# A change to a kernel

A Trainium2 kernel in raw Bass. Each change is traced through the code before it is run; then its result is given, and at the end why.

## The inputs

From the reference program:

~~~python
kernel_name = 'mk_prb_d1_jaxref_r8_9a3f7e'
_drawn_inputs = setup_inputs
def setup_inputs(seed: int=0):
    np.random.seed(seed)
    _w = jnp.asarray
    def _L0_attn_setup():
        import jax, jax.numpy as jnp
        import numpy as np
        B, S, E, H = (4, 256, 128, 16)
        D = E // H
        def _split_heads(x):
            b, s, _ = x.shape
            return x.reshape(b, s, H, D).transpose(0, 2, 1, 3)
        key = jax.random.key(seed)
        ks = jax.random.split(key, 6)
        scale = 1.0 / np.sqrt(E)
        return {'inputs': jax.random.normal(ks[0], (B, S, E), dtype=jnp.float32), 'Wq': jax.random.normal(ks[1], (E, E), dtype=jnp.float32) * scale, 'bq': jnp.zeros((E,), dtype=jnp.float32), 'Wk': jax.random.normal(ks[2], (E, E), dtype=jnp.float32) * scale, 'bk': jnp.zeros((E,), dtype=jnp.float32), 'Wv': jax.random.normal(ks[3], (E, E), dtype=jnp.float32) * scale, 'bv': jnp.zeros((E,), dtype=jnp.float32), 'Wo': jax.random.normal(ks[4], (E, E), dtype=jnp.float32) * scale, 'bo': jnp.zeros((E,), dtype=jnp.float32)}
    _L0_attn_in = _L0_attn_setup()
    def _L0_ffn_setup():
        import jax, jax.numpy as jnp
        import numpy as np
        TOP_K = 2
        key = jax.random.key(seed)
        k0, k1, k2, k3, k4 = jax.random.split(key, 5)
        B, S, D, H, E = (4, 256, 128, 256, 8)
        x = jax.random.normal(k0, (B, S, D), dtype=jnp.float32)
        router_w = jax.random.normal(k1, (E, D), dtype=jnp.float32) * D ** (-0.5)
        w_gate = jax.random.normal(k2, (E, D, H), dtype=jnp.float32) * D ** (-0.5)
        w_up = jax.random.normal(k3, (E, D, H), dtype=jnp.float32) * D ** (-0.5)
        w_down = jax.random.normal(k4, (E, H, D), dtype=jnp.float32) * H ** (-0.5)
        return {'x': x, 'router_w': router_w, 'w_gate': w_gate, 'w_up': w_up, 'w_down': w_down}
    _L0_ffn_in = _L0_ffn_setup()
    _d = {'L0_attn_inputs': _L0_attn_in['inputs'], 'L0_attn_Wq': _L0_attn_in['Wq'], 'L0_attn_bq': _L0_attn_in['bq'], 'L0_attn_Wk': _L0_attn_in['Wk'], 'L0_attn_bk': _L0_attn_in['bk'], 'L0_attn_Wv': _L0_attn_in['Wv'], 'L0_attn_bv': _L0_attn_in['bv'], 'L0_attn_Wo': _L0_attn_in['Wo'], 'L0_attn_bo': _L0_attn_in['bo'], 'L0_ffn_router_w': _L0_ffn_in['router_w'], 'L0_ffn_w_gate': _L0_ffn_in['w_gate'], 'L0_ffn_w_up': _L0_ffn_in['w_up'], 'L0_ffn_w_down': _L0_ffn_in['w_down']}
    _x0 = _d['L0_attn_inputs']
    _d['L0_attn_inputs'] = jax.random.normal(jax.random.fold_in(jax.random.key(seed), 1), (4, 1024, 128), dtype=_x0.dtype)
    del _x0
    return _d
def setup_inputs(seed=0):
    import zlib
    import numpy as np
    out = dict(_drawn_inputs(seed))
    spreads = {'L0_attn_bq': (0.0, 0.8),
     'L0_attn_bk': (0.0, 0.8),
     'L0_attn_bv': (0.0, 0.1),
     'L0_attn_bo': (0.0, 0.1)}
    factors = {}
    for name, (base, spread) in spreads.items():
        noise = np.random.default_rng([zlib.crc32(name.encode()), seed]).standard_normal(out[name].shape)
        drawn = base * np.exp(spread * noise) if base else spread * noise
        out[name] = jnp.asarray(drawn.astype(out[name].dtype))
    for name, factor in factors.items():
        out[name] = (out[name] * factor).astype(out[name].dtype)
    return out
~~~

## The kernel

This version passes the check below. Parts that the changes do not touch are left out, as marked.

~~~python
from contextlib import ExitStack
import numpy as np
import concourse.bass as bass
from concourse import mybir
F32 = mybir.dt.float32
BF16 = mybir.dt.bfloat16
ALU = mybir.AluOpType
ACT = mybir.ActivationFunctionType
AX = mybir.AxisListType
P = 128
B, S, E = 4, 1024, 128
H = 16
D = E // H
NE = 8
F = 256
T = B * S
NT = T // P
CH = 512
NC = T // CH
TPC = CH // P
HG = 4
NG = B * H // HG
NH = 2 * NG
KT = S // P
PARTS = 3
ROWS = PARTS * PARTS * D
SHIFT = 96
KX = SHIFT
KS = SHIFT + PARTS
NBUF = 3
SCALE = float(np.float32(1.0) / np.sqrt(np.float32(D)))
EPS = 1e-5
BIG = 1.7e38
TILES = 2 * NT + NE
BREAK = NH - 6
LOADS = 16 * (PARTS + PARTS * PARTS)
def build(nc, x, Wq, bq, Wk, bk, Wv, bv, Wo, bo, router_w, w_gate, w_up, w_down, out):
    ctx = ExitStack()
    with ctx:
        ctx.enter_context(nc.allow_non_contiguous_dma(reason="bias columns"))
        def sb(name, shape, dt=F32):
            return ctx.enter_context(nc.sbuf_tensor(name, shape, dt))
        def sem(name):
            return ctx.enter_context(nc.semaphore(name))
        def dram(name, shape, dt):
            return nc.dram_tensor(name, shape, dt).ap()
# ... lines 47 to 58 left out
        probs = sb("probs", [P, 2, HG, CH])
# ... lines 60 to 73 left out
        before = sb("before", [P, P], BF16)
# ... lines 75 to 83 left out
        counts = sb("counts", [P, 6, NE])
# ... lines 85 to 87 left out
        tile_expert = sb("tile_expert", [P, TILES], mybir.dt.int32)
# ... lines 89 to 104 left out
        vx = [sb(f"vx{s}", [P, KT, HG, 32]) for s in range(NBUF)]
# ... lines 106 to 111 left out
        def late_tile(s, k):
            return late[s][:, k * CH:(k + 1) * CH]
        ps = ctx.enter_context(nc.psum_tensor("ps", [P, 8, CH], F32))
# ... lines 115 to 117 left out
        def sems(name, n=2):
            return [sem(f"{name}{k}") for k in range(n)]
# ... lines 120 to 131 left out
        scores_ready, exp_done, pv_done = sem("scores_ready"), sem("exp_done"), sem("pv_done")
# ... lines 133 to 137 left out
        xgT_ready, gu_ready, silu_ready, hid_ready, hid_T, hidT_ready, down_done, result_ready, result_out = (
            sems(n) for n in ("xgT_ready", "gu_ready", "silu_ready", "hid_ready", "hid_T", "hidT_ready", "down_done",
                              "result_ready", "result_out"))
        a_staged, a_T, a_sb, a_proj, a_sum, y_ready = (sems(n) for n in (
            "a_staged", "a_T", "a_sb", "a_proj", "a_sum", "y_ready"))
        x2_in, x2_ready, y_out = sems("x2_in"), sems("x2_ready"), sems("y_out")
        def past(eng, s, k, unit=1):
            if type(k) is not int or k > 0:
                eng.wait_ge(s, unit * k)
        def over_pairs(eng, pair):
            pair(0)
            with eng.Fori(1, NC // 2) as i:
                pair(i)
        def over_tiles(eng, tile):
            for k in range(4):
                tile(0, k)
            with eng.Fori(1, TILES // 4 - 1) as i:
                for k in range(4):
                    tile(i, k)
            for k in range(4):
                tile(TILES // 4 - 1, k)
        def exists(i, k):
            return type(i) is not int or 0 <= 4 * i + k < TILES
        def used(i, k, slots=2):
            return 4 // slots * i + k // slots
        def group(i, c):
            return 3 * i + c // 2
        def buf(c):
            return (c // 2) % NBUF
        def turn(i, c):
            return i + c // 2 // NBUF
        def over_halves(eng, step, experts=None):
            for c in range(2):
                step(0, c, c)
            with eng.Fori(0, (BREAK - 2) // 6) as i:
                for c in range(2, 8):
                    step(i, c, None)
            if experts:
                experts()
            for c in range(BREAK, NH):
                step(0, c, c)
        block = ctx.enter_context(nc.Block())
        @block.sync
        def _(sp):
# ... lines 182 to 198 left out
            sp.dma_start(slots_dram.rearrange("(p a c) e -> p a (c e)", p=P, c=8),
                         zeros.rearrange("p (a n) -> p a n", a=1).broadcast_to([P, TILES // 8, 8 * E])).then_inc(zeros_stored, 16)
            for e in range(NE):
                sp.dma_start(w_gu[:, e, 0, :], w_gate[e]).then_inc(ffn_in, 16)
# ... lines 203 to 212 left out
            def load_group(g, s):
                k_src = parts_dram[1].rearrange("b g a k (d h) t -> (b g) (k d) a (h t)", h=HG)[bass.ds(g, 1)] \
                    .rearrange("g r a t -> (g r) a t")
                for copy in range(PARTS):
                    r = copy * PARTS * D
                    sp.dma_start(k_sb[s][r:r + PARTS * D].rearrange("r a h t -> r a (h t)"), k_src).then_inc(qk_in[s], 16)
                for part in range(PARTS):
                    q_src = parts_dram[0].rearrange("b g a k (d h) t -> (b g) k d a (h t)", h=HG)[bass.ds(g, 1), part] \
                        .rearrange("g r a t -> (g r) a t")
                    for copy in range(PARTS):
                        r = (part * PARTS + copy) * D
                        sp.dma_start(q_sb[s][r:r + D].rearrange("r a h t -> r a (h t)"), q_src).then_inc(qk_in[s], 16)
# ... lines 225 to 227 left out
            def shift_rows(i, c):
                n = 6 * i + c
                sp.wait_ge(m_split, n + 1)
                sp.dma_start(shift_dram[c % 2].rearrange("k a t -> a k t"), m_parts[:, c % 2]).then_inc(m_stored, 16)
                sp.wait_ge(m_stored, 16 * n + 16)
                sp.dma_start(q_sb[buf(c)][SHIFT:SHIFT + PARTS, c % 2].rearrange("r h q -> r (h q)"),
                               shift_dram[c % 2].rearrange("k a t -> k (a t)")).then_inc(m_in, 16)
            sp.wait_ge(qk_in[0], LOADS)
            shift_rows(0, 0)
            def step(i, c, n):
                if c % 2 == 0 and c >= 2 and (n is None or n + 4 < NH):
                    if c >= 4:
                        for z in range(2):
                            sp.wait_ge(late_stored[z], 16 * PARTS * (NC - 2))
                    sp.wait_ge(scores_ready, 8 * KT * group(i, c))
                    load_group(group(i, c + 4), buf(c + 4))
                if n is None or n + 1 < NH:
                    shift_rows(i, c + 1)
            def experts():
                def load(i, k):
                    sp.dma_start(xg[:, k % 4, :], slots_dram[bass.ds((4 * i + k) * P, P), :]).then_inc(xg_in[k % 4], 16)
                def tile(i, k):
                    if exists(i, k + 4):
                        sp.wait_ge(xg_T[k], used(i, k, 4) + 1)
                        load(i, k + 4)
                    if exists(i, k - 4):
                        store(i, k - 4)
                def store(i, k):
                    sp.wait_ge(result_ready[k % 2], used(i, k) + 1)
                    sp.dma_start(results_dram[bass.ds((4 * i + k) * P, P), :], result[:, k % 2, :]).then_inc(result_out[k % 2], 16)
                sp.wait_ge(scattered, 16 * 2 * NT)
                for k in range(4):
                    load(0, k)
                over_tiles(sp, tile)
                for k in range(4):
                    store(TILES // 4 - 1, k)
            over_halves(sp, step, experts)
            sp.wait_ge(attn_ready, NH)
            def load_x(c, s):
                sp.dma_start(late_tile(s, 3).rearrange("p (q e) -> p q e", e=E),
                             x_c[bass.ds(c, 1)].rearrange("c p q e -> (c p) q e")).then_inc(x2_in[s], 16)
            def store_y(c, s):
                sp.dma_start(out_c[bass.ds(c, 1)].rearrange("c p q e -> (c p) q e"),
                             late_tile(2, s).rearrange("p (q e) -> p q e", e=E)).then_inc(y_out[s], 16)
            for s in range(2):
# ... lines 273 to 284 left out
        def _(pool):
# ... lines 286 to 298 left out
            pool.wait_ge(rows_const, k)
            pool.iota(steps_i[:, :], [[1, TILES]], base=0, channel_multiplier=0).then_inc(steps_ready, 1)
            pool.memset(before[:, :], 1.0).then_inc(before_step, 1)
            pool.wait_ge(before_step, 1)
            pool.affine_select(out=before[:, :], in_=before[:, :], compare_op=ALU.is_ge, fill=0.0, base=-1,
                               pattern=[[1, P]], channel_multiplier=-1).then_inc(before_step, 1)
            def split(c, z, m, stored):
                pool.wait_ge(qk_ready[z], c + 1)
                if stored:
                    pool.wait_ge(*stored)
                f, r = qk_f[:, z, c * CH:(c + 1) * CH], rest[:, 1, :]
                for k in range(PARTS):
                    src = f if k == 0 else r
# ... lines 312 to 320 left out
            for c in range(2):
                split(c, 1, c, (first_stored[1], 16 * PARTS) if c else None)
            m = 2
            for c in range(2, NC):
# ... lines 325 to 333 left out
            for k in range(2):
                for n in range(NT):
                    pool.indirect_dma_start(out=slots_dram, out_offset=bass.IndirectOffsetOnAxis(ap=slot[:, k, n:n + 1], axis=0),
                                            in_=x_all[:, n, :], in_offset=None).then_inc(scattered, 16)
            for s in range(2):
                pool.wait_ge(result_out[s], 16 * TILES // 2)
            pool.wait_ge(scattered, 16 * 2 * NT)
            for k in range(2):
                for n in range(NT):
                    pool.indirect_dma_start(out=picked[k][:, n, :], out_offset=None, in_=results_dram,
                                            in_offset=bass.IndirectOffsetOnAxis(ap=slot[:, k, n:n + 1], axis=0)).then_inc(picked_in, 16)
            pool.wait_ge(picked_in, 16 * 2 * NT)
            for k in range(2):
# ... lines 347 to 354 left out
        def _(act):
# ... lines 356 to 359 left out
            def pair(i):
                for s in range(2):
                    act.wait_ge(xn_T[s], i + 1)
                    past(act, v_ps[s], i)
                    act.activation(xnT_st[:, s, :], ps[:, s, :], ACT.Copy).then_inc(xnT_ready[s], 1)
                for s in range(2):
                    for z in range(2):
                        c = 2 * i + s
                        act.wait_ge(qk_ps[z], c + 1)
                        act.activation(qk_f[:, z, bass.ds(c * CH, CH)], ps[:, 6 + z, :], ACT.Identity, bias=bqk[:, z:z + 1],
                                       scale=SCALE if z == 0 else 1.0).then_inc(qk_ready[z], 1)
            act.wait_ge(const_step, NE + 4)
            over_pairs(act, pair)
            act.wait_ge(gexp_in, 1)
            act.activation(gm[:, 2], gm[:, 1], ACT.Exp).then_inc(gexp_out, 1)
            act.wait_ge(routed, 1)
            act.wait_ge(zeros_stored, 16)
            def step(i, c, n):
                for kt in range(KT):
                    u = KT * (6 * i + c) + kt
                    for h in range(HG):
                        act.wait_ge(scores_ready, 4 * u + h + 1)
                        if h == 0 and (n is None or u >= 2):
                            act.wait_ge(pv_done, u - 1)
                        act.activation(probs[:, kt % 2, h], ps[:, h % 2, :], ACT.Exp).then_inc(exp_done, 1)
                    if kt == 0 and (n is None or n >= 1):
                        evacuate(i, c - 1)
            def evacuate(i, c):
                n = 6 * i + c
                act.wait_ge(pv_done, KT * n + KT)
                act.activation(oT[:, c % 2, :], ps[:, 6, :], ACT.Copy).then_inc(o_out, 1)
            def experts():
                def tile(i, k):
                    s = k % 2
                    act.wait_ge(gu_ready[s], used(i, k) + 1)
                    past(act, hid_ready[s], used(i, k))
                    act.activation(silu[:, s, :], ps[:, s, 0:F], ACT.Silu).then_inc(silu_ready[s], 1)
                    if exists(i, k - 1):
                        turn_hidden(i, k - 1)
                def turn_hidden(i, k):
                    s = k % 2
                    act.wait_ge(hid_T[s], used(i, k) + 1)
                    past(act, down_done[s], used(i, k))
                    act.activation(hidT[:, s, :], ps[:, 2 + s, 0:F], ACT.Copy).then_inc(hidT_ready[s], 1)
                over_tiles(act, tile)
                turn_hidden(TILES // 4 - 1, 3)
            over_halves(act, step, experts)
            evacuate(0, NH - 1)
            def pair(i):
                for s in range(2):
                    act.wait_ge(a_T[s], i + 1)
                    past(act, a_proj[s], i)
                    act.activation(late_tile(s, 1), ps[:, s, :], ACT.Copy).then_inc(a_sb[s], 1)
            over_pairs(act, pair)
        @block.vector
        def _(dve):
            step_no = [0]
            def then(ins):
                step_no[0] += 1
                ins.then_inc(mom_step, 1)
                dve.wait_ge(mom_step, step_no[0])
            dve.memset(zeros, 0.0).then_inc(zeros_ready, 1)
            dve.memset(ones[:, :], 1.0)
            dve.memset(ones_f[:, :], 1.0)
            dve.memset(rank[:, :], 0.0).then_inc(const_step, 1)
            dve.wait_ge(const_step, 1)
            for e in range(NE):
                dve.memset(rank[:, e:e + 1], float(NE - e)).then_inc(const_step, 1)
            for g in range(NBUF):
                dve.memset(vx[g][:, :, :, D:D + 1], 1.0)
                dve.memset(vx[g][:, :, :, D + 1:32], 0.0).then_inc(vx_const, 1)
            for k in range(4):
                dve.wait_ge(x_in[k], 16)
                with dve.Fori(k * NT // 4, (k + 1) * NT // 4) as n:
                    dve.bn_stats(stats[:, bass.ds(n, 1), :].rearrange("p a s -> p (a s)"),
                                 x_all[:, bass.ds(n, 1), :].rearrange("p a e -> p (a e)")).then_inc(stat_done, 1)
            dve.wait_ge(stat_done, NT)
            mean_e, m2_e, mean_o, m2_o = (stats[:, :, k] for k in (1, 2, 4, 5))
            then(dve.tensor_tensor(mom[:, 0, :], mean_e, mean_o, ALU.add))
            then(dve.tensor_scalar(mom[:, 0, :], mom[:, 0, :], 0.5, None, ALU.mult))
            then(dve.tensor_tensor(mom[:, 1, :], mean_e, mean_o, ALU.subtract))
            then(dve.scalar_tensor_tensor(mom[:, 1, :], mom[:, 1, :], 0.25, mom[:, 1, :], ALU.mult, ALU.mult))
            then(dve.tensor_tensor(mom[:, 2, :], m2_e, m2_o, ALU.add))
            then(dve.scalar_tensor_tensor(mom[:, 2, :], mom[:, 2, :], 1.0 / E, mom[:, 1, :], ALU.mult, ALU.add))
            dve.tensor_scalar(mom[:, 3, :], mom[:, 2, :], EPS, None, ALU.add).then_inc(var_ready, 1)
            dve.wait_ge(std_ready, 1)
            then(dve.reciprocal(mom[:, 1, :], mom[:, 4, :]))
# ... lines 447 to 450 left out
            dve.wait_ge(small_in, 16 * (3 + 2 * HG * D))
            dve.tensor_scalar(bqk[:, 0:1], bq_in[:, :], SCALE, None, ALU.mult).then_inc(const_step, 1)
            def pair(i):
                for s in range(2):
                    past(dve, xn_T[s], i)
                    c = 2 * i + s
                    for j in range(TPC):
                        n = c * TPC + j
                        ins = dve.tensor_scalar(xn[:, s, j, :], x_all[:, bass.ds(n, 1), :].rearrange("p a e -> p (a e)"),
                                                mom[:, 0, bass.ds(n, 1)], mom[:, 1, bass.ds(n, 1)],
                                                ALU.subtract, ALU.mult)
                    ins.then_inc(xn_ready[s], 1)
                    dve.wait_ge(xn_ready[s], i + 1)
                    dve.tensor_scalar(x_all[:, bass.ds(c * TPC, TPC), :], xn[:, s], 1.0, None, ALU.mult).then_inc(xn_kept[s], 1)
                for s in range(2):
                    c = 2 * i + s
                    dve.wait_ge(v_ps[s], i + 1)
                    dve.tensor_tensor(v_all[:, bass.ds(i, 1), :, s * TPC:(s + 1) * TPC, :]
                                      .rearrange("p b g k c -> p (b k) g c"),
                                      ps[:, 2 + s, :].rearrange("p (k g c) -> p k g c", k=TPC, g=HG),
                                      bv_row[:, :].rearrange("p (a g c) -> p a g c", a=1, g=HG)
                                      .broadcast_to([P, TPC, HG, HG * D]), ALU.add)
                    dve.tensor_copy(lg[:, bass.ds(c * TPC, TPC), :],
                                    ps[:, 4 + s, 0:TPC * NE].rearrange("p (j e) -> p j e", e=NE)).then_inc(v_ready[s], 1)
            over_pairs(dve, pair)
            for c in range(2):
                dve.wait_ge(qk_ready[0], c + 1)
                if c:
                    dve.wait_ge(first_stored[0], 16 * PARTS)
                f, r = qk_f[:, 0, c * CH:(c + 1) * CH], rest[:, 0, :]
                for k in range(PARTS):
                    src = f if k == 0 else r
# ... lines 483 to 490 left out
            def fill_v(g, s):
                dve.tensor_scalar(vx[s][:, :, :, 0:D],
                                  v_all[:, :, :, :, :].rearrange("p b g k (h d) -> p (b g) k h d", d=D)[:, bass.ds(g, 1)]
                                  .rearrange("p a k h d -> p (a k) h d"), 1.0, None, ALU.mult).then_inc(vx_ready, 1)
            for s in range(2):
                dve.wait_ge(v_ready[s], NC // 2)
# ... lines 497 to 502 left out
            def bc(v):
                return v.rearrange("p (n a) -> p n a", a=1).broadcast_to([P, NT, NE])
            def largest(logits, k):
                then(dve.tensor_reduce(gm[:, 0, k, :], logits, AX.X, ALU.max))
                then(dve.tensor_tensor(gt[:, 0], logits, bc(gm[:, 0, k, :]), ALU.is_equal))
                then(dve.tensor_tensor(gt[:, 0], gt[:, 0], rank_bc, ALU.mult))
                then(dve.tensor_reduce(gm[:, 7, k, :], gt[:, 0], AX.X, ALU.max))
                then(dve.tensor_tensor(gt[:, 1 + k], rank_bc, bc(gm[:, 7, k, :]), ALU.is_equal))
# ... lines 511 to 515 left out
            dve.wait_ge(gexp_out, 1)
            then(dve.tensor_scalar(gm[:, 3], gm[:, 2], 1.0, None, ALU.add))
            then(dve.reciprocal(gm[:, 4], gm[:, 3]))
            then(dve.tensor_tensor(gm[:, 5, 0, :], gm[:, 4, 0, :], gm[:, 4, 1, :], ALU.add))
            then(dve.tensor_scalar(gm[:, 5, 0, :], gm[:, 5, 0, :], 1e-10, None, ALU.add))
            then(dve.reciprocal(gm[:, 5, 1, :], gm[:, 5, 0, :]))
            for k in range(2):
# ... lines 523 to 532 left out
            last = slot_map[:, 0, :, NT - 1:NT].rearrange("p e n -> p (e n)")
            then(dve.tensor_tensor(counts[:, 0, :], last, first, ALU.subtract))
            dve.wait_ge(steps_ready, 1)
            then(dve.tensor_copy(steps[:, :], steps_i[:, :]))
            then(dve.tensor_scalar(counts[:, 1, :], counts[:, 0, :], 1.0 / P, None, ALU.mult))
            then(dve.tensor_tensor(over[:, :, :], counts[:, 1, :].rearrange("p (e a) -> p e a", a=1).broadcast_to([P, NE, NT]),
                                   steps[:, 0:NT].rearrange("p (a n) -> p a n", a=1).broadcast_to([P, NE, NT]), ALU.is_gt))
            then(dve.tensor_reduce(counts[:, 2, :], over[:, :, :], AX.X, ALU.add))
            then(dve.tensor_tensor_scan(counts[:, 3, :], ones_f[:, 0:NE], counts[:, 2, :], 0.0, ALU.mult, ALU.add))
            then(dve.tensor_tensor(counts[:, 4, :], counts[:, 3, :], counts[:, 2, :], ALU.subtract))
            then(dve.scalar_tensor_tensor(counts[:, 5, :], counts[:, 4, :], float(P), first, ALU.mult, ALU.subtract))
            then(dve.tensor_tensor(slot_map[:, 1], slot_map[:, 1],
                                   counts[:, 5, :].rearrange("p (e a) -> p e a", a=1).broadcast_to([P, NE, NT]), ALU.add))
            then(dve.tensor_tensor(slot_map[:, 1], slot_map[:, 1], in_tile, ALU.add))
            for k in range(2):
# ... lines 548 to 550 left out
            then(dve.tensor_tensor(tile_e[:, :, 0:NE - 1],
                                   counts[:, 3, 0:NE - 1].rearrange("p (a e) -> p a e", a=1).broadcast_to([P, TILES, NE - 1]),
                                   steps[:, :].rearrange("p (t a) -> p t a", a=1).broadcast_to([P, TILES, NE - 1]), ALU.is_le))
            then(dve.tensor_reduce(tile_f[:, :], tile_e[:, :, 0:NE - 1], AX.X, ALU.add))
            dve.tensor_copy(tile_expert[:, :], tile_f[:, :]).then_inc(routed, 1)
            def maxima(i, c, kt, reused=True):
                n = 6 * i + c
                if kt == 0 and reused:
                    dve.wait_ge(m_T, n - 1)
                for r in (2 * kt, 2 * kt + 1):
                    dve.wait_ge(x_ready, 16 * n + r + 1)
                    dve.tensor_reduce(mneg[:, c % 2, r:r + 1], ps[:, 2 + 2 * (r % 2):4 + 2 * (r % 2), :], AX.XY, ALU.max,
                                      negate=True).then_inc(max_done, 1)
# ... lines 564 to 578 left out
            def divide(i, c):
                n = 6 * i + c
                o = ps[:, 7, :].rearrange("p (a c) -> p a c", c=32)
                dve.wait_ge(o_T, n + 1)
                dve.reciprocal(recip[:, c % 2, :], o[:, :, D:D + 1].rearrange("p a c -> p (a c)")).then_inc(recip_ready, 1)
                dve.wait_ge(recip_ready, n + 1)
                dve.tensor_tensor(attn_all[:, bass.ds(n, 1), :, :].rearrange("p n q (h d) -> p (n q h) d", d=D),
                                  o[:, :, 0:D],
                                  recip[:, c % 2, :].rearrange("p (a c) -> p a c", c=1).broadcast_to([P, HG * TPC, D]),
                                  ALU.mult).then_inc(attn_ready, 1)
            for c in range(2):
                for kt in range(KT):
                    maxima(0, c, kt, False)
            split_max(0, 0, False)
            def step(i, c, n):
                if c % 2 == 0 and c >= 2 and (n is None or n + 4 < NH):
                    dve.wait_ge(pv_done, 2 * KT * group(i, c))
                    fill_v(group(i, c + 4), buf(c + 4))
                if n is None and c == 4:
                    dve.wait_ge(split_late[0], NC - 2)
                for kt in range(KT):
                    if n is None or n + 2 < NH:
                        maxima(i, c + 2, kt)
                    if kt == 3 and (n is None or n + 1 < NH):
                        split_max(i, c + 1, n is None or n >= 1)
                    if kt == 6 and (n is None or n >= 1):
                        divide(i, c - 1)
            def experts():
                def tile(i, k):
                    s = k % 2
                    if exists(i, k + 2):
                        take(i, k + 2)
                    dve.wait_ge(silu_ready[s], used(i, k) + 1)
                    past(dve, hid_T[s], used(i, k))
                    dve.tensor_tensor(hid[:, s, :], silu[:, s, :], ps[:, s, F:2 * F], ALU.mult).then_inc(hid_ready[s], 1)
                    if exists(i, k - 2):
                        give(i, k - 2)
                def take(i, k):
                    s = k % 2
                    dve.wait_ge(xg_T[k % 4], used(i, k, 4) + 1)
                    past(dve, gu_ready[s], used(i, k))
                    dve.tensor_copy(xgT[:, s, :], ps[:, 7, 0:P]).then_inc(xgT_ready[s], 1)
                def give(i, k):
                    s = k % 2
                    dve.wait_ge(down_done[s], used(i, k) + 1)
                    past(dve, result_out[s], used(i, k), 16)
                    dve.tensor_copy(result[:, s, :], ps[:, 4 + s, 0:E]).then_inc(result_ready[s], 1)
                take(0, 0)
                take(0, 1)
                over_tiles(dve, tile)
                give(TILES // 4 - 1, 2)
                give(TILES // 4 - 1, 3)
            over_halves(dve, step, experts)
            divide(0, NH - 1)
            dve.wait_ge(attn_ready, NH)
            def pair(i):
                for s in range(2):
                    past(dve, a_T[s], i)
                    for q in range(TPC):
                        ins = dve.tensor_scalar(late_tile(s, 0)[:, q * E:(q + 1) * E].rearrange("p (g c) -> p g c", g=HG),
                                              qk_f[:, 0, :].rearrange("p (b g a q c) -> p b a q g c", b=B, g=HG, a=2, q=TPC)
                                              [:, bass.ds(i, 1), s, q].rearrange("p b g c -> p (b g) c"), 1.0, None, ALU.mult)
                    ins.then_inc(a_staged[s], 1)
                    dve.wait_ge(x2_in[s], 16 * i + 16)
                    past(dve, y_ready[s], i)
                    dve.tensor_tensor(late_tile(s, 2).rearrange("p (q e) -> p q e", e=E),
                                      late_tile(s, 3).rearrange("p (q e) -> p q e", e=E),
                                      x_all[:, bass.ds((2 * i + s) * TPC, TPC), :], ALU.add).then_inc(a_sum[s], 1)
                for s in range(2):
                    dve.wait_ge(a_proj[s], i + 1)
                    dve.wait_ge(a_sum[s], i + 1)
                    past(dve, y_out[s], i, 16)
                    dve.tensor_tensor(late_tile(2, s), ps[:, 2 + s, :], late_tile(s, 2), ALU.add).then_inc(y_ready[s], 1)
            dve.wait_ge(mixed_step, 4)
            over_pairs(dve, pair)
        @block.tensor
        def _(pe):
# ... lines 656 to 661 left out
            def pair(i):
                for s in range(2):
                    pe.wait_ge(xn_ready[s], i + 1)
                    past(pe, xnT_ready[s], i)
                    for j in range(TPC):
                        mm = pe.transpose(ps[:, s, j * P:(j + 1) * P], xn[:, s, j, :], ident[:, :])
                    mm.then_inc(xn_T[s], 1)
                for s in range(2):
                    pe.wait_ge(xnT_ready[s], i + 1)
                    for z in range(2):
                        past(pe, qk_ready[z], 2 * i + s)
                        pe.matmul(ps[:, 6 + z, :], wqk[:, z, :], xnT_st[:, s, :], start=True, stop=True).then_inc(qk_ps[z], 1)
                    past(pe, v_ready[s], i)
                    for j in range(TPC):
                        tok = xnT_st[:, s, j * P:(j + 1) * P]
                        pe.matmul(ps[:, 4 + s, j * NE:(j + 1) * NE], tok, rwT[:, :], start=True, stop=True)
                        mm = pe.matmul(ps[:, 2 + s, j * E:(j + 1) * E], tok, wv[:, :], start=True, stop=True)
                    mm.then_inc(v_ps[s], 1)
            over_pairs(pe, pair)
            pe.wait_ge(chosen_ready, 1)
# ... lines 682 to 692 left out
            def maxima(i, c, r):
                n, s = 6 * i + c, buf(c)
                if r == 0 and c % 2 == 0:
                    pe.wait_ge(qk_in[s], LOADS * (turn(i, c) + 1))
                h, q = r // TPC, r % TPC
                if c >= 1 or r >= 2:
                    pe.wait_ge(max_done, 16 * n + r - 1)
                for half in range(2):
                    mm = pe.matmul(ps[:, 2 + 2 * (r % 2) + half, :], q_sb[s][0:KX, c % 2, h, q * P:(q + 1) * P],
                                   k_sb[s][0:KX, half, h, :], start=True, stop=True)
                mm.then_inc(x_ready, 1)
            def turn_max(i, c, first):
                n = 6 * i + c
                pe.wait_ge(max_done, 16 * n + 16)
                if not first:
                    pe.wait_ge(attn_ready, n - 2)
                pe.transpose(ps[0:HG * TPC, 7, 0:P], mneg[:, c % 2, :], ident[:, :]).then_inc(m_T, 1)
            def turn_output(i, c):
                n = 6 * i + c
                pe.wait_ge(o_out, n + 1)
                if type(n) is int and n >= NH - 2:
                    pe.wait_ge(attn_ready, n)
                else:
                    pe.wait_ge(m_read, n + 3)
                for q in range(TPC):
                    mm = pe.transpose(ps[:, 7, q * P:(q + 1) * P], oT[:, c % 2, q * P:(q + 1) * P], ident[:, :])
                mm.then_inc(o_T, 1)
            def scores(i, c, kt, h, first):
                n, s = 6 * i + c, buf(c)
                if kt == 0 and h == 0:
                    pe.wait_ge(m_in, 16 * n + 16)
                if not first:
                    pe.wait_ge(exp_done, 4 * (KT * n + kt) + h - 1)
                pe.matmul(ps[:, h % 2, :], k_sb[s][0:KS, kt // 4, h, kt % 4 * P:(kt % 4 + 1) * P],
                          q_sb[s][0:KS, c % 2, h, :], start=True, stop=True).then_inc(scores_ready, 1)
            def weigh(i, c, kt):
                n, s = 6 * i + c, buf(c)
                pe.wait_ge(exp_done, 4 * (KT * n + kt) + 4)
                if kt == 0:
                    if c >= 1:
                        pe.wait_ge(o_out, n)
                    if c % 2 == 0:
                        pe.wait_ge(vx_ready, group(i, c) + 1)
                for h in range(HG):
                    mm = pe.matmul(ps[32 * h:32 * h + 32, 6, :], vx[s][:, kt, h, :], probs[:, kt % 2, h, :],
                                   start=(kt == 0), stop=(kt == KT - 1))
                mm.then_inc(pv_done, 1)
            for c in range(2):
                for kt in range(KT):
                    for r in (2 * kt, 2 * kt + 1):
                        maxima(0, c, r)
            turn_max(0, 0, True)
            def step(i, c, n):
                for kt in range(KT):
                    scores(i, c, kt, 0, n == 0 and kt == 0)
                    if n is None or n + 2 < NH:
                        maxima(i, c + 2, 2 * kt)
                    scores(i, c, kt, 1, n == 0 and kt == 0)
                    if kt >= 1:
                        weigh(i, c, kt - 1)
                    elif n is None or n >= 1:
                        weigh(i, c - 1, KT - 1)
                    scores(i, c, kt, 2, False)
                    if n is None or n + 2 < NH:
                        maxima(i, c + 2, 2 * kt + 1)
                    scores(i, c, kt, 3, False)
                    if kt == 2 and (n is None or n + 1 < NH):
                        turn_max(i, c + 1, n is not None and n < 2)
                    if kt == 5 and (n is None or n >= 1):
                        turn_output(i, c - 1)
            def experts():
                pe.wait_ge(ffn_in, 16 * (2 * NE + 1))
                pe.wait_ge(exp_done, 4 * KT * BREAK)
                pe.wait_ge(max_done, 16 * (BREAK + 2))
                pe.wait_ge(attn_ready, BREAK - 1)
                pe.wait_ge(m_read, BREAK + 1)
                def expert(i, k):
                    return pe.value_load(tile_expert[0:1, bass.ds(4 * i + k, 1)], min_val=0, max_val=NE - 1)
                def take(i, k):
                    pe.wait_ge(xg_in[k % 4], 16 * (used(i, k, 4) + 1))
                    if exists(i, k - 1):
                        pe.wait_ge(xgT_ready[(k - 1) % 2], used(i, k - 1) + 1)
                    pe.transpose(ps[:, 7, 0:P], xg[:, k % 4, :], ident[:, :]).then_inc(xg_T[k % 4], 1)
                def turn_hidden(i, k):
                    s = k % 2
                    pe.wait_ge(hid_ready[s], used(i, k) + 1)
                    past(pe, hidT_ready[s], used(i, k))
                    for f in range(F // P):
                        mm = pe.transpose(ps[:, 2 + s, f * P:(f + 1) * P], hid[:, s, f * P:(f + 1) * P], ident[:, :])
                    mm.then_inc(hid_T[s], 1)
                def down(i, k):
                    s, e = k % 2, expert(i, k)
                    pe.wait_ge(hidT_ready[s], used(i, k) + 1)
                    past(pe, result_ready[s], used(i, k))
                    for f in range(F // P):
                        mm = pe.matmul(ps[:, 4 + s, 0:E], hidT[:, s, f * P:(f + 1) * P],
                                       w_dn[:, bass.ds(e, 1), f].rearrange("p e d -> p (e d)"),
                                       start=(f == 0), stop=(f == F // P - 1))
                    mm.then_inc(down_done[s], 1)
                def tile(i, k):
                    s, e = k % 2, expert(i, k)
                    pe.wait_ge(xgT_ready[s], used(i, k) + 1)
                    past(pe, hid_ready[s], used(i, k))
                    pe.matmul(ps[:, s, :], xgT[:, s, :], w_gu[:, bass.ds(e, 1)].rearrange("p e a f -> p (e a f)"),
                              start=True, stop=True).then_inc(gu_ready[s], 1)
                    if exists(i, k + 2):
                        take(i, k + 2)
                    if exists(i, k - 1):
                        turn_hidden(i, k - 1)
                    if exists(i, k - 2):
                        down(i, k - 2)
                take(0, 0)
                take(0, 1)
                over_tiles(pe, tile)
                turn_hidden(TILES // 4 - 1, 3)
                down(TILES // 4 - 1, 2)
                down(TILES // 4 - 1, 3)
                for s in range(2):
                    pe.wait_ge(result_ready[s], TILES // 2)
            over_halves(pe, step, experts)
            weigh(0, NH - 1, KT - 1)
            turn_output(0, NH - 1)
            def pair(i):
                for s in range(2):
                    pe.wait_ge(a_staged[s], i + 1)
                    past(pe, a_sb[s], i)
                    for q in range(TPC):
                        mm = pe.transpose(ps[:, s, q * P:(q + 1) * P], late_tile(s, 0)[:, q * P:(q + 1) * P], ident[:, :])
                    mm.then_inc(a_T[s], 1)
                for s in range(2):
                    pe.wait_ge(a_sb[s], i + 1)
                    past(pe, y_ready[s], i)
                    for q in range(TPC):
                        mm = pe.matmul(ps[:, 2 + s, q * E:(q + 1) * E], late_tile(s, 1)[:, q * P:(q + 1) * P], wo[:, :],
                                       start=True, stop=True)
                    mm.then_inc(a_proj[s], 1)
            over_pairs(pe, pair)
_INS = ["L0_attn_inputs", "L0_attn_Wq", "L0_attn_bq", "L0_attn_Wk", "L0_attn_bk", "L0_attn_Wv", "L0_attn_bv",
        "L0_attn_Wo", "L0_attn_bo", "L0_ffn_router_w", "L0_ffn_w_gate", "L0_ffn_w_up", "L0_ffn_w_down"]
def kernel(**inputs):
    import concourse.bacc as bacc
    from concourse.bass_utils import run_bass_kernel_spmd
    nc = bacc.Bacc("TRN2", target_bir_lowering=False, num_devices=1)
    arrays, args = {}, []
    for name in _INS:
        a = np.ascontiguousarray(inputs[name])
        arrays[name] = a
        args.append(nc.dram_tensor(name, a.shape, mybir.dt.from_np(a.dtype), kind="ExternalInput").ap())
    y = nc.dram_tensor("y", (B, S, E), F32, kind="ExternalOutput").ap()
    build(nc, *args, y)
    return run_bass_kernel_spmd(nc, [arrays], core_ids=[0]).results[0]["y"]
~~~

## The check

Each version is built for the chip and then run in the instruction-level simulator with its race detector on. The run must end, and the outputs must be finite and agree with the reference within bounds. A version can fail by a data race, a semaphore race, a deadlock, NaN or inf, wrong values, a read of memory that it has not written, or a refusal by the build. The simulator fills memory that was never written with NaN and refuses most reads of bytes that still belong to an earlier tile.

## Change 1, to the kernel above

~~~diff
--- before.py
+++ after.py
@@ -392,14 +392,12 @@
                 def tile(i, k):
                     s = k % 2
                     act.wait_ge(gu_ready[s], used(i, k) + 1)
-                    past(act, hid_ready[s], used(i, k))
                     act.activation(silu[:, s, :], ps[:, s, 0:F], ACT.Silu).then_inc(silu_ready[s], 1)
                     if exists(i, k - 1):
                         turn_hidden(i, k - 1)
                 def turn_hidden(i, k):
                     s = k % 2
                     act.wait_ge(hid_T[s], used(i, k) + 1)
-                    past(act, down_done[s], used(i, k))
                     act.activation(hidT[:, s, :], ps[:, 2 + s, 0:F], ACT.Copy).then_inc(hidT_ready[s], 1)
                 over_tiles(act, tile)
                 turn_hidden(TILES // 4 - 1, 3)
@@ -609,14 +607,12 @@
                     if exists(i, k + 2):
                         take(i, k + 2)
                     dve.wait_ge(silu_ready[s], used(i, k) + 1)
-                    past(dve, hid_T[s], used(i, k))
                     dve.tensor_tensor(hid[:, s, :], silu[:, s, :], ps[:, s, F:2 * F], ALU.mult).then_inc(hid_ready[s], 1)
                     if exists(i, k - 2):
                         give(i, k - 2)
                 def take(i, k):
                     s = k % 2
                     dve.wait_ge(xg_T[k % 4], used(i, k, 4) + 1)
-                    past(dve, gu_ready[s], used(i, k))
                     dve.tensor_copy(xgT[:, s, :], ps[:, 7, 0:P]).then_inc(xgT_ready[s], 1)
                 def give(i, k):
                     s = k % 2
@@ -725,37 +721,43 @@
                     pe.wait_ge(exp_done, 4 * (KT * n + kt) + h - 1)
                 pe.matmul(ps[:, h % 2, :], k_sb[s][0:KS, kt // 4, h, kt % 4 * P:(kt % 4 + 1) * P],
                           q_sb[s][0:KS, c % 2, h, :], start=True, stop=True).then_inc(scores_ready, 1)
-            def weigh(i, c, kt):
+            def weigh(i, c, kt, half):
                 n, s = 6 * i + c, buf(c)
-                pe.wait_ge(exp_done, 4 * (KT * n + kt) + 4)
-                if kt == 0:
+                if half == 0:
+                    pe.wait_ge(exp_done, 4 * (KT * n + kt) + 4)
+                if kt == 0 and half == 0:
                     if c >= 1:
                         pe.wait_ge(o_out, n)
                     if c % 2 == 0:
                         pe.wait_ge(vx_ready, group(i, c) + 1)
                 for h in range(HG):
-                    mm = pe.matmul(ps[32 * h:32 * h + 32, 6, :], vx[s][:, kt, h, :], probs[:, kt % 2, h, :],
-                                   start=(kt == 0), stop=(kt == KT - 1))
-                mm.then_inc(pv_done, 1)
+                    mm = pe.matmul(ps[32 * h:32 * h + 32, 6, half * CH // 2:(half + 1) * CH // 2], vx[s][:, kt, h, :],
+                                   probs[:, kt % 2, h, half * CH // 2:(half + 1) * CH // 2],
+                                   start=(kt == 0 and half == 0), stop=(kt == KT - 1 and half == 1))
+                if half == 1:
+                    mm.then_inc(pv_done, 1)
             for c in range(2):
                 for kt in range(KT):
                     for r in (2 * kt, 2 * kt + 1):
                         maxima(0, c, r)
             turn_max(0, 0, True)
+            def weigh_before(i, c, kt, half, n):
+                if kt >= 1:
+                    weigh(i, c, kt - 1, half)
+                elif n is None or n >= 1:
+                    weigh(i, c - 1, KT - 1, half)
             def step(i, c, n):
                 for kt in range(KT):
                     scores(i, c, kt, 0, n == 0 and kt == 0)
                     if n is None or n + 2 < NH:
                         maxima(i, c + 2, 2 * kt)
                     scores(i, c, kt, 1, n == 0 and kt == 0)
-                    if kt >= 1:
-                        weigh(i, c, kt - 1)
-                    elif n is None or n >= 1:
-                        weigh(i, c - 1, KT - 1)
+                    weigh_before(i, c, kt, 0, n)
                     scores(i, c, kt, 2, False)
                     if n is None or n + 2 < NH:
                         maxima(i, c + 2, 2 * kt + 1)
                     scores(i, c, kt, 3, False)
+                    weigh_before(i, c, kt, 1, n)
                     if kt == 2 and (n is None or n + 1 < NH):
                         turn_max(i, c + 1, n is not None and n < 2)
                     if kt == 5 and (n is None or n >= 1):
@@ -767,7 +769,9 @@
                 pe.wait_ge(attn_ready, BREAK - 1)
                 pe.wait_ge(m_read, BREAK + 1)
                 def expert(i, k):
-                    return pe.value_load(tile_expert[0:1, bass.ds(4 * i + k, 1)], min_val=0, max_val=NE - 1)
+                    return nc.values_load(tile_expert[0:1, bass.ds(4 * i + k, 1)], engines=[mybir.EngineType.PE],
+                                          min_val=0, max_val=NE - 1,
+                                          skip_runtime_bounds_check_because="it counts how many of seven ends are passed")
                 def take(i, k):
                     pe.wait_ge(xg_in[k % 4], 16 * (used(i, k, 4) + 1))
                     if exists(i, k - 1):
@@ -776,14 +780,12 @@
                 def turn_hidden(i, k):
                     s = k % 2
                     pe.wait_ge(hid_ready[s], used(i, k) + 1)
-                    past(pe, hidT_ready[s], used(i, k))
                     for f in range(F // P):
                         mm = pe.transpose(ps[:, 2 + s, f * P:(f + 1) * P], hid[:, s, f * P:(f + 1) * P], ident[:, :])
                     mm.then_inc(hid_T[s], 1)
                 def down(i, k):
                     s, e = k % 2, expert(i, k)
                     pe.wait_ge(hidT_ready[s], used(i, k) + 1)
-                    past(pe, result_ready[s], used(i, k))
                     for f in range(F // P):
                         mm = pe.matmul(ps[:, 4 + s, 0:E], hidT[:, s, f * P:(f + 1) * P],
                                        w_dn[:, bass.ds(e, 1), f].rearrange("p e d -> p (e d)"),
@@ -792,7 +794,6 @@
                 def tile(i, k):
                     s, e = k % 2, expert(i, k)
                     pe.wait_ge(xgT_ready[s], used(i, k) + 1)
-                    past(pe, hid_ready[s], used(i, k))
                     pe.matmul(ps[:, s, :], xgT[:, s, :], w_gu[:, bass.ds(e, 1)].rearrange("p e a f -> p (e a f)"),
                               start=True, stop=True).then_inc(gu_ready[s], 1)
                     if exists(i, k + 2):
@@ -810,7 +811,8 @@
                 for s in range(2):
                     pe.wait_ge(result_ready[s], TILES // 2)
             over_halves(pe, step, experts)
-            weigh(0, NH - 1, KT - 1)
+            weigh(0, NH - 1, KT - 1, 0)
+            weigh(0, NH - 1, KT - 1, 1)
             turn_output(0, NH - 1)
             def pair(i):
                 for s in range(2):
~~~

### Trace

1. The diff, hunk by hunk.
 - ACT `experts`: `tile` loses its `hid_ready[s]` wait before writing `silu[:, s]`. `turn_hidden` loses `down_done[s]` before writing `hidT[:, s]`.
 - DVE `experts`: `tile` loses `hid_T[s]` before writing `hid[:, s]`. `take` loses `gu_ready[s]` before writing `xgT[:, s]`.
 - PE `weigh` gains `half`. Bank 6 is written 256 columns at a time, with start, stop, waits and the `pv_done` increment moved.
 - PE `step`: half 0 sits after scores 1 and half 1 after scores 3, through `weigh_before`.
 - PE `expert`: `value_load` becomes `nc.values_load(... engines=[PE])`.
 - PE `turn_hidden` loses `hidT_ready[s]` (banks 2, 3). `down` loses `result_ready[s]` (banks 4, 5). `tile` loses `hid_ready[s]` (banks 0, 1).
 - The tail calls `weigh` twice.

2. Accumulation in bank 6. At kt=0, half 0, each of four matmuls has start=True in its own quadrant 32h..32h+31 and columns 0..255. The Trainium skill (PSUM) states that such a matmul clears the written bits of the whole 2 KiB bank on the quadrants written. Half 1 at kt=0 has start=False on columns 256..511, where the bits are clear, so it overwrites. For kt=1..7 the set bits make both halves add. No start follows half 0 in any quadrant. Stop at half 1 only has no effect on the bits. Shapes match: output 32 x 256, moving 128 x 256, stationary 128 x 32. Values come out the same.

3. Can the later `pv_done` deadlock? Let u = 8n+kt. Step u on PE runs weigh u-1. ACT's exp (u, h=0) waits `pv_done >= u-1`, supplied by weigh u-2, whose half 1 ended step u-1. Scores 2 and 3 of step u wait `exp_done` 4u+1 and 4u+2, which need exps h=0 and h=1 only. For u=8: exp h=0 wants 7, and weigh 6 in step 7 supplied the seventh. `evacuate` at kt=0 follows exp h=3 and waits 8; half 1 of weigh 7 comes after scores 3 of step 8, which waits for exp h=1 only. There is no cycle.

4. Does half 1 outlive its `probs` slot or its bank? exp u+1 overwrites slot (u-1)%2 after `pv_done >= u`, incremented by half 1 of weigh u-1. Bank 6 is read by `evacuate` after `pv_done` 8n+8, and the next kt=0 half 0 waits `o_out >= n+1`, half 1 following it on PE. `fill_v` waits `pv_done` 16·group, also counted after half 1. At the break (26), weigh of half 25, kt 7 stays pending while experts use banks 0 to 5 and 7, so bank 6 is kept. The tail's two calls bring `pv_done` to 256. These orders hold.

5. `expert`: the same element of `tile_expert`, loaded on PE, range 0..7; the sum counts seven comparisons. The table was ready before ACT passed `routed`, and PE's `exp_done` wait lies behind that. The Trainium skill does not say how the builder treats the skipped bounds check; no printed line speaks against it.

6. Number the tiles t = 4i+k, 0..71 (TILES = 64+8 = 72). The PE order in tile t is gu(t), take(t+2), turn_hidden(t-1), down(t-2). The DVE order is take(t+2), hid(t), give(t-2). The ACT order is silu(t), turn_hidden(t-1).

7. Removed `hid_ready` before gu(t) and silu(t). In PE tile t-1, turn_hidden(t-2) waits hid_ready of t-2. For t=2, tile 1 runs turn_hidden(0) with `hid_ready[0] >= 1`; for t=71, tile 70 runs turn_hidden(69). So banks 0/1 and `silu` are free, the latter through `gu_ready`.

8. Removed `hid_T` before hid(t): silu_ready(t) follows gu(t), which follows turn_hidden(t-2) on PE. The skill's tensor engine page says MATMULs start and complete in program order, so the reads of `hid` are over. Removed `gu_ready` before take(t): xg_T(t) comes from PE tile t-2 after gu(t-2). Removed `down_done` before ACT's turn_hidden(t): hid_T(t) comes from PE tile t+1, and down(t-2) was in tile t. All three are implied.

9. Removed `hidT_ready` before PE's turn_hidden(t): down(t-2) in tile t waits it. For t=71, called after the loop, down(69) ran in tile 71. Implied.

10. Removed `result_ready` before down(t): has give(t-2) finished reading bank 4+s? In steady state down(t) is in PE tile t+2, just after turn_hidden(t+1), which waits hid_ready(t+1). DVE runs hid(t+1) in tile t+1, after give(t-2) in tile t, and DVE is strict FIFO. With t=2: down(2) in tile 4 follows a wait for hid(3), and give(0) was in DVE tile 2. With t=40: hid(41) follows give(38). Ordered there.

11. The tail differs. PE runs turn_hidden(71), down(70), down(71). For down(70), turn_hidden(71) waits `hid_ready[1] >= 36`, i.e. hid(71), which follows give(68) in DVE tile 70. Fine.
 For down(71), give(69) is needed, on bank 5. In DVE `tile(17, 3)`, hid(71) comes first and give(69) after it. PE's remaining wait is `hidT_ready[1] >= 36`, which leads back to hid_T(71), then hid(71), still before give(69). No turn_hidden(72) exists to supply the later DVE wait. The removed line was `result_ready[1] >= 35`, exactly give(69). `down(70)` waits only `hidT_ready[0]`, and PE's final `result_ready` waits come after both downs.

12. Could give(69) be ordered otherwise? It waits `down_done[1] >= 35` and `result_out[1] >= 16*34`, a DMA completion that PE never observes at this point. PE may write `ps[:, 5, 0:E]` for tile 71 while DVE still has to read, or is reading, tile 69's result there. Both touch all partitions and columns 0..127 of one bank.

13. Weighing: the split accumulation and six of the seven removed waits are covered. The seventh is covered for t up to 70 and uncovered for t=71. A detector that works on ordering should report PE's write of bank 5 against DVE's read. Wrong values are only a possible consequence on some schedules, and rank below it. Forecast: a data race.

Verdict before the run: it fails with a data race (chance of passing: 6 in 100).

### Result

The version failed with a data race.

~~~text
PsumBankConflict: PSUM bank conflict (core 0): PE WRITE(ps) and the earlier DVE READ(ps) both use PSUM bank 5, partitions 0-31, and nothing orders them: the earlier instruction is DVE instruction #1031 and engine PE is only synchronized with DVE instructions through #1030.
Prior Instruction I-4371 : DVE TensorCopy wait:S[result_out1]>=544 out=[dt.float32@shared_set+2432:[[2560, 128], [1, 128]]] in=[dt.float32@ps_set+2560:[[4096, 128], [1, 128]]]  update:S[result_ready1]++1
Current Instruction I-7781 :  PE Matmult out=[dt.float32@ps_set+2560:[[4096, 128], [1, 128]]] in=[dt.float32@w_dn_set:R[PE_tmp_7779][[2048, 128], [1, 128]], dt.float32@shared_set+2048:[[2560, 128], [1, 128]]] start_tensor_calc=True stop_tensor_calc=False tile_size=(128, 128) tile_position=(0, 0) 
~~~

## Trying a fix

Steps 11 and 12 found this fault. The wait `result_out1` >= 544, 16 * 34, marks DVE #1031 as `give` of tile 69. I-7781 is `down` of tile 71; PE knows DVE only through #1030. That call alone needs `result_ready[1]` >= 35.

~~~diff
--- before.py
+++ after.py
@@ -808,4 +808,5 @@
                 turn_hidden(TILES // 4 - 1, 3)
                 down(TILES // 4 - 1, 2)
+                pe.wait_ge(result_ready[1], TILES // 2 - 1)
                 down(TILES // 4 - 1, 3)
                 for s in range(2):
~~~

`TILES // 2 - 1` is 35, the count that `give` of tile 69 brings, so its read of bank 5 precedes PE's write. That `give` needs `down` of tile 69 and the store of tile 67, neither of which waits for the new line, so no deadlock. Tile 71's increment follows `down` of tile 71, hence the wait. The other removed waits stay implied. The remaining risk is a fault in the split weighing after the break, which this stop may have hidden. Chance of passing: 94 in 100.

The patched version passed the check.

The pass confirms that ordering the last `down` behind `give` of tile 69 removes the reported conflict; the patched version was not run on a chip. The patch cures the fault and undoes no hunk. It gives up only the overlap of that one `down` with that `give`. Restoring `past(pe, result_ready[s], used(i, k))` in `down` would supply the same order, with waits that the loop does not need. No run tested the other hunks one by one.

## Why change 1 failed

The rule comes from the code and the message: a PE write into a PSUM bank and quadrant must be ordered after the last DVE read of that bank and quadrant, by a wait of its own or by one that implies that order. In the passing kernel `past(pe, result_ready[s], used(i, k))` in `down` was that wait for every tile from 2 on, the last included; tiles 0 and 1 have no earlier `give` to wait for.

A chip run is exposed too (not run). The Trainium skill (PSUM) says a TensorE write and a VectorE read at once on one bank and quadrant raise `PSUM_COLLISION` and corrupt reads, and a late `give` would copy tile 71's sums.

The trace in hindsight. The forecast was right. Step 11 decided it by running the tail by hand after step 10 had shown the loop covered, and it named the missing count. Step 12 held as well: the `result_out` wait could not supply the order.

The patched version passed with everything else kept. That agrees, in the simulator and for all hunks together, with the expectation of steps 2 to 4 on the halves of bank 6, with step 5 on `nc.values_load`, and with steps 7 to 9 on the six other removed waits.

To carry over. When waits are removed from a software-pipelined loop because a later stage implies them, run the drained tail by hand: for the last use of each slot, check that the instruction giving the implied order still exists and comes after the access it must cover.
